# First raw-Bass version of a macaron layer: routed top-2 FFN with block-sorted gather and scatter, causal attention, and the same FFN again

A Trainium2 kernel in raw Bass, reviewed for correctness before it was run.

## The reference

~~~python
import numpy as np
import jax
import jax.numpy as jnp
def _softmax(x, axis=-1):
    return jax.nn.softmax(x, axis=axis)
def _gelu(x):
    return jax.nn.gelu(x, approximate=True)
def _silu(x):
    return jax.nn.silu(x)
def _sigmoid(x):
    return jax.nn.sigmoid(x)
def _layernorm(x, axis=-1, eps=1e-05):
    m = jnp.mean(x, axis=axis, keepdims=True)
    v = jnp.var(x, axis=axis, keepdims=True)
    return (x - m) / jnp.sqrt(v + eps)
def _scatter_add(tgt, idx, src, axis=0):
    return tgt.at[idx].add(src)
def _segment_sum(src, seg, n):
    return jax.ops.segment_sum(src, seg, n)
kernel_name = 'mk_macaron_d1_jaxref_r8_4761d8'
def setup_inputs(seed: int=0):
    np.random.seed(seed)
    _w = jnp.asarray
    def _L0_attn_setup():
        import jax, jax.numpy as jnp
        import numpy as np
        B, S, D = (2, 256, 256)
        H = 16
        HD = D // H
        key = jax.random.key(seed)
        ks = jax.random.split(key, 6)
        s = 1.0 / np.sqrt(D)
        return {'inputs': jax.random.normal(ks[0], (B, S, D), dtype=jnp.float32), 'w_q': jax.random.normal(ks[1], (D, D), dtype=jnp.float32) * s, 'w_k': jax.random.normal(ks[2], (D, D), dtype=jnp.float32) * s, 'w_v': jax.random.normal(ks[3], (D, D), dtype=jnp.float32) * s, 'w_o': jax.random.normal(ks[4], (D, D), dtype=jnp.float32) * s, 'b_o': jax.random.normal(ks[5], (D,), dtype=jnp.float32) * 0.02}
    _L0_attn_in = _L0_attn_setup()
    def _L0_ffn_setup():
        import jax, jax.numpy as jnp
        import numpy as np
        NUM_EXPERTS = 8
        TOP_K = 2
        key = jax.random.key(seed)
        ks = jax.random.split(key, 5)
        B, L, D, H = (2, 256, 256, 512)
        return {'layer_input': jax.random.normal(ks[0], (B, L, D), jnp.float32), 'router_weight': jax.random.normal(ks[1], (NUM_EXPERTS, D), jnp.float32) * 0.02, 'w_in': jax.random.normal(ks[2], (NUM_EXPERTS, 2 * H, D), jnp.float32) * 0.02, 'w_out': jax.random.normal(ks[3], (NUM_EXPERTS, D, H), jnp.float32) * 0.02, 'bias': jax.random.normal(ks[4], (D,), jnp.float32) * 0.02}
    _L0_ffn_in = _L0_ffn_setup()
    _d = {'L0_attn_inputs': _L0_attn_in['inputs'], 'L0_attn_w_q': _L0_attn_in['w_q'], 'L0_attn_w_k': _L0_attn_in['w_k'], 'L0_attn_w_v': _L0_attn_in['w_v'], 'L0_attn_w_o': _L0_attn_in['w_o'], 'L0_attn_b_o': _L0_attn_in['b_o'], 'L0_ffn_router_weight': _L0_ffn_in['router_weight'], 'L0_ffn_w_in': _L0_ffn_in['w_in'], 'L0_ffn_w_out': _L0_ffn_in['w_out'], 'L0_ffn_bias': _L0_ffn_in['bias']}
    _x0 = _d['L0_attn_inputs']
    _d['L0_attn_inputs'] = jax.random.normal(jax.random.fold_in(jax.random.key(seed), 1), (4, 256, 256), dtype=_x0.dtype)
    del _x0
    return _d
def reference(L0_attn_inputs, L0_attn_w_q, L0_attn_w_k, L0_attn_w_v, L0_attn_w_o, L0_attn_b_o, L0_ffn_router_weight, L0_ffn_w_in, L0_ffn_w_out, L0_ffn_bias):
    def _L0_attn_ref(inputs, w_q, w_k, w_v, w_o, b_o):
        import jax, jax.numpy as jnp
        import numpy as np
        B, S, D = (2, 256, 256)
        H = 16
        HD = D // H
        b, t, _ = inputs.shape
        q = (inputs @ w_q.T).reshape(b, t, H, HD)
        k = (inputs @ w_k.T).reshape(b, t, H, HD)
        v = (inputs @ w_v.T).reshape(b, t, H, HD)
        scores = jnp.einsum('bqhd,bkhd->bhqk', q, k)
        causal = jnp.triu(jnp.ones((t, t), dtype=bool), k=1)
        scores = jnp.where(causal, -jnp.inf, scores)
        scale = jnp.float32(t) ** 0.5
        attn = jax.nn.softmax(scores / scale, axis=-1)
        ctx = jnp.einsum('bhqk,bkhd->bqhd', attn, v).reshape(b, t, D)
        return ctx @ w_o.T + b_o
    def _L0_ffn_ref(layer_input, router_weight, w_in, w_out, bias):
        import jax, jax.numpy as jnp
        import numpy as np
        NUM_EXPERTS = 8
        TOP_K = 2
        B, L, D = layer_input.shape
        x = layer_input.reshape(-1, D)
        T = x.shape[0]
        logits = (x @ router_weight.T).astype(jnp.float32)
        top_vals, top_idx = jax.lax.top_k(logits, TOP_K)
        top_gates = jax.nn.softmax(top_vals, axis=1).astype(x.dtype)
        dense_gates = jnp.zeros((T, NUM_EXPERTS), x.dtype)
        dense_gates = dense_gates.at[jnp.arange(T)[:, None], top_idx].set(top_gates)
        def expert_step(acc, ew):
            wi, wo, g = ew
            h = x @ wi.T
            a, b = jnp.split(h, 2, axis=-1)
            o = jax.nn.silu(a) * b @ wo.T
            return (acc + g[:, None] * o, None)
        acc, _ = jax.lax.scan(expert_step, jnp.zeros_like(x), (w_in, w_out, dense_gates.T))
        return acc.reshape(B, L, D) + bias
    x = L0_attn_inputs
    x = x + 0.5 * _L0_ffn_ref(_layernorm(x, axis=-1), L0_ffn_router_weight, L0_ffn_w_in, L0_ffn_w_out, L0_ffn_bias)
    x = x + _L0_attn_ref(_layernorm(x, axis=-1), L0_attn_w_q, L0_attn_w_k, L0_attn_w_v, L0_attn_w_o, L0_attn_b_o)
    x = x + 0.5 * _L0_ffn_ref(_layernorm(x, axis=-1), L0_ffn_router_weight, L0_ffn_w_in, L0_ffn_w_out, L0_ffn_bias)
    return x
_drawn_inputs = setup_inputs
def setup_inputs(seed=0):
    import zlib
    import numpy as np
    out = dict(_drawn_inputs(seed))
    spreads = {}
    factors = {'L0_attn_b_o': 2.732,
     'L0_ffn_router_weight': 3.912,
     'L0_ffn_w_in': 3.387,
     'L0_ffn_w_out': 3.394}
    for name, (base, spread) in spreads.items():
        noise = np.random.default_rng([zlib.crc32(name.encode()), seed]).standard_normal(out[name].shape)
        drawn = base * np.exp(spread * noise) if base else spread * noise
        out[name] = jnp.asarray(drawn.astype(out[name].dtype))
    for name, factor in factors.items():
        out[name] = (out[name] * factor).astype(out[name].dtype)
    return out
~~~

## The kernel

A first version; none has passed the check yet.

The kernel keeps all weights in SBUF and runs norm, MoE FFN, attention and a second MoE FFN with hand-placed semaphores on five engines. Each FFN pass ranks the 2048 token-expert pairs with one-hot matmuls and packs them into 23 blocks of 128 rows, one expert per block. It gathers rows from a DRAM copy of the normalised input, runs the blocks through a software pipeline, scatters results to per-pair rows and combines them with the gates. Attention loops over the batch with masked per-head keys, an additive causal mask from an identity matmul, and a ones column in V for the softmax sums.

~~~python
from contextlib import ExitStack
import concourse.bass as bass
from concourse import mybir
ALU = mybir.AluOpType
ACT = mybir.ActivationFunctionType
F32 = mybir.dt.float32
F16 = mybir.dt.float16
BF16 = mybir.dt.bfloat16
I32 = mybir.dt.int32
AX_X = mybir.AxisListType.X
P = 128
BATCH, SEQ, D = 4, 256, 256
T = BATCH * SEQ
TILES = T // P
DK = D // P
E, TOPK, H = 8, 2, 512
HK = H // P
HEADS, HD = 16, 16
HPC = P // HD
VW = HD + 1
BLOCKS = (TOPK * T + E * (P - 1)) // P
EVEN, ODD = (BLOCKS + 1) // 2, BLOCKS // 2
PAIRS = TOPK * TILES
NEG = -1.0e30
EPS = 1e-5
def build(nc, x_in, wq_in, wk_in, wv_in, wo_in, bo_in, wr_in, win_in, wout_in, bias_in, out):
    with ExitStack() as ctx:
        def sb(name, shape, dt=F32):
            return ctx.enter_context(nc.sbuf_tensor(name, shape, dt))
        def sem(name):
            return ctx.enter_context(nc.semaphore(name))
        bank = [ctx.enter_context(nc.psum_tensor(f"bank{i}", [P, 512], F32)) for i in range(8)]
        xn_dram = nc.dram_tensor("xn_scratch", (T, D), F32, kind="Internal").ap()
        y_dram = nc.dram_tensor("y_scratch", (TOPK * T + BLOCKS * P, D), F32, kind="Internal").ap()
        w_in = sb("w_in", [P, E, DK, 2 * H])
        w_out = sb("w_out", [P, E, HK, D])
        wq, wk, wv, wo = (sb(n, [P, DK, D]) for n in ("wq", "wk", "wv", "wo"))
        wr = sb("wr", [P, DK, E])
        bias_half = sb("bias_half", [P, D])
        bo = sb("bo", [P, D])
        ident = sb("ident", [P, P])
        ident_b = sb("ident_b", [P, P], BF16)
        neg_mask = sb("neg_mask", [P, P], BF16)
        before = sb("before", [P, P], F16)
        ones = sb("ones", [P, P], F16)
        col = sb("col", [P, P])
        rev = sb("rev", [P, E])
        block_edge = sb("block_edge", [P, E])
        expert_before = sb("expert_before", [P, E, E])
        block_no = sb("block_no", [P, BLOCKS])
        pair_id = sb("pair_id", [P, PAIRS])
        trash_id = sb("trash_id", [P, BLOCKS])
        head_mask = sb("head_mask", [P, HPC])
        minus_half = sb("minus_half", [P, TILES])
        x = sb("x", [P, TILES, D])
        xn = sb("xn", [P, TILES, D])
        xnT = sb("xnT", [P, DK, T])
        stats = sb("stats", [P, TILES, 6])
        mv = sb("mv", [P, TILES, 2])
        var_eps = sb("var_eps", [P, TILES])
        rstd = sb("rstd", [P, TILES])
        logits = sb("logits", [P, TILES, E])
        logits2 = sb("logits2", [P, TILES, E])
        top = sb("top", [P, TOPK, TILES])
        hit = sb("hit", [P, TILES, E])
        first = sb("first", [P, TILES])
        choice = sb("choice", [P, TOPK, TILES, E])
        chosen = sb("chosen", [P, TILES, E], F16)
        gap = sb("gap", [P, TILES])
        e1 = sb("e1", [P, TILES])
        den = sb("den", [P, TILES])
        gate = sb("gate", [P, TOPK, TILES])
        over_edge = sb("over_edge", [P, E, E])
        n_blocks = sb("n_blocks", [P, E])
        first_block = sb("first_block", [P, E])
        end_block = sb("end_block", [P, E])
        place = sb("place", [P, TILES, E])
        placed = sb("placed", [P, TOPK, TILES, E])
        slot = sb("slot", [P, PAIRS])
        slot_i = sb("slot_i", [P, PAIRS], I32)
        row_i = sb("row_i", [P, PAIRS], I32)
        blk_i = sb("blk_i", [P, PAIRS], I32)
        row_hot = sb("row_hot", [P, PAIRS, P], F16)
        blk_hot = sb("blk_hot", [P, PAIRS, BLOCKS])
        blk_pair = sb("blk_pair", [P, PAIRS, BLOCKS], F16)
        pair_of = sb("pair_of", [P, BLOCKS])
        empty = sb("empty", [P, BLOCKS])
        wrap = sb("wrap", [P, BLOCKS])
        scatter_row = sb("scatter_row", [P, BLOCKS], I32)
        gather_row = sb("gather_row", [P, BLOCKS], I32)
        past = sb("past", [P, BLOCKS, E])
        block_expert_f = sb("block_expert_f", [P, BLOCKS])
        block_expert = sb("block_expert", [P, BLOCKS], I32)
        gather_now = [sb(f"gather_now{u}", [P, 1], I32) for u in range(2)]
        scatter_now = [sb(f"scatter_now{u}", [P, 1], I32) for u in range(2)]
        xb = [sb(f"xb{u}", [P, D]) for u in range(2)]
        xT = [sb(f"xT{u}", [P, DK, P]) for u in range(2)]
        sa = [sb(f"sa{u}", [P, H]) for u in range(2)]
        g = [sb(f"g{u}", [P, H]) for u in range(2)]
        gT = sb("gT", [P, HK, P])
        y = [sb(f"y{u}", [P, D]) for u in range(2)]
        y_in = sb("y_in", [P, TOPK, TILES, D])
        qT = sb("qT", [P, DK, SEQ])
        kT = sb("kT", [P, DK, SEQ])
        k_head = [sb(f"k_head{u}", [P, SEQ]) for u in range(4)]
        v = sb("v", [P, TILES, HEADS, VW])
        neg_max = [sb(f"neg_max{u}", [P, 2]) for u in range(4)]
        probs = [sb(f"probs{u}", [P, 3, P]) for u in range(3)]
        probsT = [sb(f"probsT{u}", [P, 3, P]) for u in range(2)]
        inv_sum = sb("inv_sum", [P, 2, HEADS])
        ctxv = sb("ctxv", [P, 2, HEADS, HD])
        ctxT = sb("ctxT", [P, DK, SEQ])
        x_loaded = [sem(f"x_loaded{i}") for i in range(2)]
        small_loaded = sem("small_loaded")
        attn_w_loaded = sem("attn_w_loaded")
        win_loaded = sem("win_loaded")
        xn_stored = sem("xn_stored")
        y_loaded = sem("y_loaded")
        out_stored = sem("out_stored")
        const_step = sem("const_step")
        const_ready = sem("const_ready")
        stats_done = sem("stats_done")
        mv_done = sem("mv_done")
        var_ready = sem("var_ready")
        rstd_ready = sem("rstd_ready")
        xn_ready = sem("xn_ready")
        xnT_in_psum = sem("xnT_in_psum")
        xnT_ready = sem("xnT_ready")
        bias_added = sem("bias_added")
        x_added = sem("x_added")
        logits_done = sem("logits_done")
        route_step = sem("route_step")
        chosen_ready = sem("chosen_ready")
        gap_ready = sem("gap_ready")
        e1_ready = sem("e1_ready")
        ranks_done = sem("ranks_done")
        hot_ready = sem("hot_ready")
        pairs_done = sem("pairs_done")
        plan_ready = sem("plan_ready")
        index_copied = sem("index_copied")
        gathered = [sem(f"gathered{u}") for u in range(2)]
        xT_in_psum = sem("xT_in_psum")
        xT_ready = sem("xT_ready")
        a_done = sem("a_done")
        b_done = sem("b_done")
        silu_done = sem("silu_done")
        g_done = sem("g_done")
        gT_in_psum = sem("gT_in_psum")
        gT_ready = sem("gT_ready")
        y_done = sem("y_done")
        y_copied = sem("y_copied")
        scattered = [sem(f"scattered{u}") for u in range(2)]
        v_done = sem("v_done")
        v_ready = sem("v_ready")
        q_done = sem("q_done")
        k_done = sem("k_done")
        q_ready = sem("q_ready")
        k_ready = sem("k_ready")
        k_head_ready = sem("k_head_ready")
        scores_done = sem("scores_done")
        max_done = sem("max_done")
        probs_ready = sem("probs_ready")
        probsT_done = sem("probsT_done")
        probsT_even = sem("probsT_even")
        probsT_odd = sem("probsT_odd")
        pv_done = sem("pv_done")
        inv_ready = sem("inv_ready")
        ctx_ready = sem("ctx_ready")
        ctxT_done = sem("ctxT_done")
        ctxT_ready = sem("ctxT_ready")
        o_done = sem("o_done")
        attn_added = sem("attn_added")
        block = ctx.enter_context(nc.Block())
        def bc(ap, axis, shape):
            return ap.unsqueeze(axis).to_broadcast(shape)
        x_rows = x_in.rearrange("b (j p) d -> p (b j) d", p=P)
        out_rows = out.rearrange("b (j p) d -> p (b j) d", p=P)
        xn_rows = xn_dram.rearrange("(i p) d -> p i d", p=P)
        y_rows = y_dram[0:TOPK * T, :].rearrange("(k i p) d -> p k i d", p=P, k=TOPK)
        @block.sync
        def _(sp):
            for half in range(2):
                rows = slice(half * TILES // 2, (half + 1) * TILES // 2)
                sp.dma_start(x[:, rows, :], x_rows[:, rows, :]).then_inc(x_loaded[half], 16)
            sp.dma_start(wr[:, :, :], wr_in.rearrange("(k p) e -> p k e", p=P)).then_inc(small_loaded, 16)
            sp.dma_start(bias_half[:, :], bias_in.partition_broadcast(P)).then_inc(small_loaded, 16)
            sp.dma_start(bo[:, :], bo_in.partition_broadcast(P)).then_inc(small_loaded, 16)
            for e in range(E):
                sp.dma_start(w_in[:, e, :, :], win_in[e].rearrange("(k p) n -> p k n", p=P)).then_inc(win_loaded, 16)
                sp.dma_start(w_out[:, e, :, :], wout_in[e].rearrange("(k p) n -> p k n", p=P)).then_inc(win_loaded, 16)
            for dst, src in ((wq, wq_in), (wk, wk_in), (wv, wv_in), (wo, wo_in)):
                sp.dma_start(dst[:, :, :], src.rearrange("(k p) n -> p k n", p=P)).then_inc(attn_w_loaded, 16)
            for f in range(2):
                sp.wait_ge(xn_ready, TILES * (2 * f + 1))
                sp.dma_start(xn_rows, xn[:, :, :]).then_inc(xn_stored, 16)
                sp.wait_ge(scattered[0], 16 * EVEN * (f + 1))
                sp.wait_ge(scattered[1], 16 * ODD * (f + 1))
                for i in range(0, TILES, 2):
                    for k in range(TOPK):
                        sp.dma_start(y_in[:, k, i:i + 2, :], y_rows[:, k, i:i + 2, :]).then_inc(y_loaded, 16)
            for i in range(0, TILES, 2):
                sp.wait_ge(x_added, TILES + i + 2)
                sp.dma_start(out_rows[:, i:i + 2, :], x[:, i:i + 2, :]).then_inc(out_stored, 16)
            sp.wait_ge(out_stored, 16 * TILES // 2)
        @block.gpsimd
        def _(pool):
            steps = [0]
            def then(ins):
                steps[0] += 1
                ins.then_inc(const_step, 1)
                pool.wait_ge(const_step, steps[0])
            def iota(t, pattern, base, mult):
                then(pool.iota(t, pattern, base=base, channel_multiplier=mult, allow_small_or_imprecise_dtypes=True))
            def select(t, pattern, base, mult, op, fill):
                then(pool.affine_select(out=t, in_=t, pattern=pattern, compare_op=op, fill=fill, base=base,
                                        channel_multiplier=mult))
            then(pool.memset(ident[:, :], 0.0))
            select(ident[:, :], [[-1, P]], 0, 1, ALU.not_equal, 1.0)
            then(pool.memset(minus_half[:, :], -0.5))
            iota(rev[:, :], [[-1, E]], E, 0)
            then(pool.memset(ones[:, :], 1.0))
            then(pool.memset(before[:, :], 1.0))
            select(before[:, :], [[1, P]], 0, -1, ALU.is_gt, 0.0)
            iota(block_edge[:, :], [[P, E]], 0, 0)
            then(pool.memset(expert_before[:, :, :], 1.0))
            select(expert_before[:, :, :], [[1, E], [-1, E]], 0, 0, ALU.is_gt, 0.0)
            iota(col[:, :], [[1, P]], 0, 0)
            iota(block_no[:, :], [[1, BLOCKS]], 0, 0)
            iota(pair_id[:, :].rearrange("p (k i) -> p k i", k=TOPK), [[T, TOPK], [P, TILES]], 1, 1)
            iota(trash_id[:, :], [[P, BLOCKS]], TOPK * T + 1, 1)
            then(pool.memset(neg_mask[:, :], 0.0))
            select(neg_mask[:, :], [[-1, P]], 0, 1, ALU.is_ge, NEG)
            then(pool.tensor_copy(ident_b[:, :], ident[:, :]))
            then(pool.memset(head_mask[:, :], 1.0))
            select(head_mask[:, :], [[-HD, HPC]], 0, 1, ALU.is_ge, 0.0)
            select(head_mask[:, :], [[HD, HPC]], HD - 1, -1, ALU.is_ge, 0.0)
            pool.memset(v[:, :, :, HD:VW], 1.0).then_inc(const_ready, 1)
            pool.wait_ge(small_loaded, 48)
            then(pool.tensor_scalar(bias_half[:, :], bias_half[:, :], 0.5, None, ALU.mult))
            def inverse_root(phase):
                pool.wait_ge(var_ready, phase + 1)
                pool.tensor_tensor(rstd[:, :], var_eps[:, :], minus_half[:, :], ALU.pow).then_inc(rstd_ready, 1)
            def add_bias(phase, b):
                pool.wait_ge(xn_ready, TILES * (phase + 1))
                pool.tensor_tensor(x[:, :, :], x[:, :, :], bc(b[:, :], 1, [P, TILES, D]), ALU.add)\
                    .then_inc(bias_added, 1)
            copies = [0]
            def copy_index(now, rows, j, count):
                pool.tensor_copy(now[:, :], rows[:, bass.ds(j, 1)]).then_inc(index_copied, 1)
                pool.wait_ge(index_copied, count)
            def gather(f, j, u, count):
                pool.wait_ge(xT_in_psum, f * BLOCKS + j - 1) if not isinstance(j, int) or j >= 2 else None
                copy_index(gather_now[u], gather_row, j, count)
                pool.indirect_dma_start(out=xb[u][:, :], out_offset=None, in_=xn_dram,
                                        in_offset=bass.IndirectOffsetOnAxis(ap=gather_now[u][:, :], axis=0))\
                    .then_inc(gathered[u], 16)
            def scatter(f, j, u, count):
                pool.wait_ge(y_copied, f * BLOCKS + j + 1)
                copy_index(scatter_now[u], scatter_row, j, count)
                pool.indirect_dma_start(out=y_dram, in_=y[u][:, :], in_offset=None,
                                        out_offset=bass.IndirectOffsetOnAxis(ap=scatter_now[u][:, :], axis=0))\
                    .then_inc(scattered[u], 16)
            def ffn(f):
                inverse_root(2 * f)
                add_bias(2 * f, bias_half)
                pool.wait_ge(plan_ready, f + 1)
                pool.wait_ge(xn_stored, 16 * (f + 1))
                if f:
                    pool.wait_ge(y_loaded, 16 * TILES * f)
                c = 2 * BLOCKS * f
                gather(f, 0, 0, c + 1)
                gather(f, 1, 1, c + 2)
                c += 2
                looped = (BLOCKS - 2) // 2 * 2
                with pool.Fori(0, looped, 2) as j:
                    for u in range(2):
                        gather(f, j + 2 + u, u, j * 2 + (c + 2 * u + 1))
                        scatter(f, j + u, u, j * 2 + (c + 2 * u + 2))
                c += 2 * looped
                for j in range(looped, BLOCKS):
                    if j + 2 < BLOCKS:
                        c += 1
                        gather(f, j + 2, j % 2, c)
                    c += 1
                    scatter(f, j, j % 2, c)
            ffn(0)
            inverse_root(1)
            add_bias(1, bo)
            with pool.Fori(0, BATCH) as b:
                pool.wait_ge(k_ready, b + 1)
                for h in range(HEADS):
                    if h >= 4:
                        pool.wait_ge(scores_done, b * HEADS + (h - 3))
                    else:
                        pool.wait_ge(scores_done, b * HEADS)
                    pool.tensor_scalar(k_head[h % 4][:, :], kT[:, h // HPC, :], head_mask[:, h % HPC:h % HPC + 1],
                                       None, ALU.mult).then_inc(k_head_ready, 1)
            ffn(1)
        @block.scalar
        def _(act):
            def turn_out(phase):
                for pair in range(TILES // 2):
                    act.wait_ge(xnT_in_psum, 4 * phase + pair + 1)
                    act.activation(xnT[:, :, pair * 256:(pair + 1) * 256],
                                   bank[pair % 2][:, :].rearrange("p (k t) -> p k t", k=DK), ACT.Copy)\
                        .then_inc(xnT_ready, 1)
            def copy_xT(f, j, u):
                act.wait_ge(xT_in_psum, f * BLOCKS + j + 1)
                act.wait_ge(b_done, f * BLOCKS + j - 1) if not isinstance(j, int) or j >= 2 else None
                act.activation(xT[u][:, :, :], bank[5][:, 0:D].rearrange("p (k t) -> p k t", k=DK), ACT.Copy)\
                    .then_inc(xT_ready, 1)
            def silu(f, j, u):
                act.wait_ge(a_done, f * BLOCKS + j + 1)
                act.wait_ge(g_done, f * BLOCKS + j - 1) if not isinstance(j, int) or j >= 2 else None
                act.activation(sa[u][:, :], bank[u][:, :], ACT.Silu).then_inc(silu_done, 1)
            def copy_y(f, j, u, scatters_before):
                act.wait_ge(y_done, f * BLOCKS + j + 1)
                act.wait_ge(scattered[u], scatters_before * 16)
                act.activation(y[u][:, :], bank[6][:, 0:D], ACT.Copy).then_inc(y_copied, 1)
            def ffn(f):
                turn_out(2 * f)
                act.wait_ge(gap_ready, f + 1)
                act.activation(e1[:, :], gap[:, :], ACT.Exp).then_inc(e1_ready, 1)
                base = (EVEN * f, ODD * f)
                copy_xT(f, 0, 0)
                silu(f, 0, 0)
                copy_xT(f, 1, 1)
                looped = (BLOCKS - 2) // 2
                with act.Fori(0, looped) as i:
                    for u in range(2):
                        silu(f, i * 2 + (u + 1), 1 - u)
                        copy_xT(f, i * 2 + (u + 2), u)
                        copy_y(f, i * 2 + u, u, i + base[u])
                for j in range(2 * looped, BLOCKS):
                    if j + 1 < BLOCKS:
                        silu(f, j + 1, 1 - j % 2)
                    if j + 2 < BLOCKS:
                        copy_xT(f, j + 2, j % 2)
                    copy_y(f, j, j % 2, j // 2 + base[j % 2])
            ffn(0)
            turn_out(1)
            act.wait_ge(const_ready, 1)
            for t in range(TILES):
                act.wait_ge(v_done, t + 1)
                act.activation(v[:, t, :, 0:HD], bank[t % 3][:, 0:D].rearrange("p (h d) -> p h d", h=HEADS), ACT.Copy)\
                    .then_inc(v_ready, 1)
            with act.Fori(0, BATCH) as b:
                act.wait_ge(q_done, b + 1)
                act.activation(qT[:, :, :], bank[7][:, :].rearrange("p (k t) -> p k t", k=DK), ACT.Copy,
                               scale=1.0 / SEQ ** 0.5).then_inc(q_ready, 1)
                for t in range(HEADS + 2):
                    if t < HEADS:
                        act.wait_ge(max_done, b * HEADS + (t + 1))
                        act.wait_ge(probsT_done, b * HEADS + max(t - 2, 0))
                        act.activation(probs[t % 3][:, 0, :], bank[t % 3][:, 0:P], ACT.Exp,
                                       bias=neg_max[t % 4][:, 0:1])
                        act.activation(probs[t % 3][:, 1:3, :], bank[t % 3][:, P:3 * P].rearrange("p (k t) -> p k t", k=2),
                                       ACT.Exp, bias=neg_max[t % 4][:, 1:2]).then_inc(probs_ready, 1)
                    if t >= 2 and t % 2:
                        h = t - 2
                        act.wait_ge(probsT_done, b * HEADS + (h + 1))
                        act.wait_ge(pv_done, b * HEADS + max(h - 1, 0))
                        act.activation(probsT[1][:, :, :], bank[4][:, 0:3 * P].rearrange("p (k t) -> p k t", k=3),
                                       ACT.Copy).then_inc(probsT_odd, 1)
                act.wait_ge(ctxT_done, b + 1)
                act.activation(ctxT[:, :, :], bank[7][:, :].rearrange("p (k t) -> p k t", k=DK), ACT.Copy)\
                    .then_inc(ctxT_ready, 1)
            ffn(1)
        @block.vector
        def _(dve):
            steps = [0]
            def then(ins):
                steps[0] += 1
                ins.then_inc(route_step, 1)
                dve.wait_ge(route_step, steps[0])
            def normalise(phase):
                for i in range(TILES):
                    if phase == 0 and i % (TILES // 2) == 0:
                        dve.wait_ge(x_loaded[i // (TILES // 2)], 16)
                    last = dve.bn_stats(stats[:, i, :], x[:, i, :])
                last.then_inc(stats_done, 1)
                dve.wait_ge(stats_done, phase + 1)
                for i in range(TILES):
                    last = dve.bn_aggr(mv[:, i, :], stats[:, i, :])
                last.then_inc(mv_done, 1)
                dve.wait_ge(mv_done, phase + 1)
                dve.tensor_scalar(var_eps[:, :], mv[:, :, 1], EPS, None, ALU.add).then_inc(var_ready, 1)
                dve.wait_ge(rstd_ready, phase + 1)
                if phase:
                    dve.wait_ge(xnT_in_psum, 4 * phase)
                for i in range(TILES):
                    dve.tensor_scalar(xn[:, i, :], x[:, i, :], mv[:, i, 0:1], rstd[:, i:i + 1], ALU.subtract, ALU.mult)\
                        .then_inc(xn_ready, 1)
            def route(f):
                te = [P, TILES, E]
                dve.wait_ge(logits_done, f + 1)
                then(dve.tensor_copy(logits[:, :, :], bank[7][:, 0:TILES * E].rearrange("p (i e) -> p i e", e=E)))
                for k, values in enumerate((logits, logits2)):
                    then(dve.tensor_reduce(top[:, k, :], values[:, :, :], AX_X, ALU.max))
                    then(dve.tensor_tensor(hit[:, :, :], values[:, :, :], bc(top[:, k, :], 2, te), ALU.is_equal))
                    then(dve.tensor_tensor(hit[:, :, :], hit[:, :, :], bc(rev[:, :], 1, te), ALU.mult))
                    then(dve.tensor_reduce(first[:, :], hit[:, :, :], AX_X, ALU.max))
                    then(dve.tensor_tensor(choice[:, k, :, :], bc(rev[:, :], 1, te), bc(first[:, :], 2, te), ALU.is_equal))
                    if k == 0:
                        then(dve.scalar_tensor_tensor(logits2[:, :, :], choice[:, 0, :, :], -3.0e38, logits[:, :, :],
                                                      ALU.mult, ALU.add))
                dve.tensor_tensor(chosen[:, :, :], choice[:, 0, :, :], choice[:, 1, :, :], ALU.add).then_inc(chosen_ready, 1)
                dve.tensor_tensor(gap[:, :], top[:, 1, :], top[:, 0, :], ALU.subtract).then_inc(gap_ready, 1)
                dve.wait_ge(ranks_done, f + 1)
                then(dve.tensor_tensor(over_edge[:, :, :], bc(bank[6][:, 0:E], 2, [P, E, E]),
                                       bc(block_edge[:, :], 1, [P, E, E]), ALU.is_gt))
                then(dve.tensor_reduce(n_blocks[:, :], over_edge[:, :, :], AX_X, ALU.add))
                then(dve.tensor_tensor(over_edge[:, :, :], expert_before[:, :, :], bc(n_blocks[:, :], 1, [P, E, E]), ALU.mult))
                then(dve.tensor_reduce(first_block[:, :], over_edge[:, :, :], AX_X, ALU.add))
                then(dve.tensor_tensor(end_block[:, :], first_block[:, :], n_blocks[:, :], ALU.add))
                then(dve.scalar_tensor_tensor(place[:, :, :], bc(first_block[:, :], 1, te), float(P),
                                              bank[4][:, 0:TILES * E].rearrange("p (i e) -> p i e", e=E),
                                              ALU.mult, ALU.add))
                for k in range(TOPK):
                    then(dve.tensor_tensor(placed[:, k, :, :], choice[:, k, :, :], place[:, :, :], ALU.mult))
                then(dve.tensor_reduce(slot[:, :].rearrange("p (k i) -> p k i", k=TOPK), placed[:, :, :, :], AX_X, ALU.add))
                then(dve.tensor_copy(slot_i[:, :], slot[:, :]))
                then(dve.tensor_scalar(row_i[:, :], slot_i[:, :], P - 1, None, ALU.bitwise_and))
                then(dve.tensor_scalar(blk_i[:, :], slot_i[:, :], 7, None, ALU.logical_shift_right))
                then(dve.tensor_tensor(blk_hot[:, :, :], bc(blk_i[:, :], 2, [P, PAIRS, BLOCKS]),
                                       bc(block_no[:, :], 1, [P, PAIRS, BLOCKS]), ALU.is_equal))
                then(dve.tensor_tensor(blk_pair[:, :, :], blk_hot[:, :, :], bc(pair_id[:, :], 2, [P, PAIRS, BLOCKS]), ALU.mult))
                dve.tensor_tensor(row_hot[:, :, :], bc(row_i[:, :], 2, [P, PAIRS, P]), bc(col[:, :], 1, [P, PAIRS, P]),
                                  ALU.is_equal).then_inc(hot_ready, 1)
                then(dve.tensor_tensor(past[:, :, :], bc(end_block[:, :], 1, [P, BLOCKS, E]),
                                       bc(block_no[:, :], 2, [P, BLOCKS, E]), ALU.is_le))
                then(dve.tensor_reduce(block_expert_f[:, :], past[:, :, :], AX_X, ALU.add))
                then(dve.tensor_scalar(block_expert[:, :], block_expert_f[:, :], float(E - 1), None, ALU.min))
                dve.wait_ge(pairs_done, f + 1)
                then(dve.tensor_copy(pair_of[:, :], bank[7][:, 0:BLOCKS]))
                then(dve.scalar_tensor_tensor(empty[:, :], pair_of[:, :], 0.0, trash_id[:, :], ALU.is_equal, ALU.mult))
                then(dve.scalar_tensor_tensor(scatter_row[:, :], pair_of[:, :], 1.0, empty[:, :], ALU.subtract, ALU.add))
                then(dve.tensor_scalar(wrap[:, :], pair_of[:, :], T + 0.5, -float(T), ALU.is_gt, ALU.mult))
                then(dve.scalar_tensor_tensor(wrap[:, :], pair_of[:, :], 1.0, wrap[:, :], ALU.subtract, ALU.add))
                dve.tensor_scalar(gather_row[:, :], wrap[:, :], 0.0, None, ALU.max).then_inc(plan_ready, 1)
                dve.wait_ge(e1_ready, f + 1)
                then(dve.tensor_scalar(den[:, :], e1[:, :], 1.0, None, ALU.add))
                then(dve.reciprocal(den[:, :], den[:, :]))
                then(dve.tensor_scalar(gate[:, 0, :], den[:, :], 0.5, None, ALU.mult))
                then(dve.tensor_tensor(gate[:, 1, :], gate[:, 0, :], e1[:, :], ALU.mult))
            def gated(f, j, u):
                dve.wait_ge(b_done, f * BLOCKS + j + 1)
                dve.wait_ge(silu_done, f * BLOCKS + j + 1)
                dve.wait_ge(gT_in_psum, f * BLOCKS + j - 1) if not isinstance(j, int) or j >= 2 else None
                dve.tensor_tensor(g[u][:, :], sa[u][:, :], bank[2 + u][:, :], ALU.mult).then_inc(g_done, 1)
            def copy_gT(f, j):
                dve.wait_ge(gT_in_psum, f * BLOCKS + j + 1)
                dve.wait_ge(y_done, f * BLOCKS + j)
                dve.tensor_copy(gT[:, :, :], bank[4][:, :].rearrange("p (c t) -> p c t", c=HK)).then_inc(gT_ready, 1)
            def ffn(f):
                normalise(2 * f)
                route(f)
                gated(f, 0, 0)
                looped = (BLOCKS - 2) // 2
                with dve.Fori(0, looped) as i:
                    for u in range(2):
                        copy_gT(f, i * 2 + u)
                        gated(f, i * 2 + (u + 1), 1 - u)
                for j in range(2 * looped, BLOCKS):
                    copy_gT(f, j)
                    if j + 1 < BLOCKS:
                        gated(f, j + 1, 1 - j % 2)
                dve.wait_ge(bias_added, 2 * f + 1)
                dve.wait_ge(y_loaded, 16 * TILES * (f + 1))
                for i in range(TILES):
                    then(dve.scalar_tensor_tensor(x[:, i, :], y_in[:, 0, i, :], gate[:, 0, i:i + 1], x[:, i, :],
                                                  ALU.mult, ALU.add))
                    ins = dve.scalar_tensor_tensor(x[:, i, :], y_in[:, 1, i, :], gate[:, 1, i:i + 1], x[:, i, :],
                                                   ALU.mult, ALU.add)
                    ins.then_inc(x_added, 1)
                dve.wait_ge(x_added, TILES * (f + 1))
            ffn(0)
            normalise(1)
            dve.wait_ge(bias_added, 2)
            with dve.Fori(0, BATCH) as b:
                dve.wait_ge(k_done, b + 1)
                dve.wait_ge(k_head_ready, b * HEADS)
                dve.tensor_copy(kT[:, :, :], bank[3][:, :].rearrange("p (k t) -> p k t", k=DK)).then_inc(k_ready, 1)
                for t in range(HEADS + 2):
                    if t < HEADS:
                        dve.wait_ge(scores_done, b * HEADS + (t + 1))
                        dve.wait_ge(probs_ready, b * HEADS + max(t - 3, 0))
                        dve.tensor_reduce(neg_max[t % 4][:, 0:1], bank[t % 3][:, 0:P], AX_X, ALU.max, negate=True)
                        dve.tensor_reduce(neg_max[t % 4][:, 1:2], bank[t % 3][:, P:3 * P], AX_X, ALU.max, negate=True)\
                            .then_inc(max_done, 1)
                    if t >= 2 and t % 2 == 0:
                        h = t - 2
                        dve.wait_ge(probsT_done, b * HEADS + (h + 1))
                        dve.wait_ge(pv_done, b * HEADS + max(h - 1, 0))
                        dve.tensor_copy(probsT[0][:, :, :], bank[3][:, 0:3 * P].rearrange("p (k t) -> p k t", k=3))\
                            .then_inc(probsT_even, 1)
                dve.wait_ge(pv_done, b * HEADS + HEADS)
                for qt in range(2):
                    cv = bank[5 + qt][:, 0:HEADS * VW].rearrange("p (h w) -> p h w", w=VW)
                    ins = dve.reciprocal(inv_sum[:, qt, :], cv[:, :, HD])
                ins.then_inc(inv_ready, 1)
                dve.wait_ge(inv_ready, b + 1)
                for qt in range(2):
                    cv = bank[5 + qt][:, 0:HEADS * VW].rearrange("p (h w) -> p h w", w=VW)
                    ins = dve.tensor_tensor(ctxv[:, qt, :, :], cv[:, :, 0:HD], bc(inv_sum[:, qt, :], 2, [P, HEADS, HD]),
                                            ALU.mult)
                ins.then_inc(ctx_ready, 1)
                dve.wait_ge(o_done, b + 1)
                rows = x[:, bass.ds(b * 2, 2), :]
                dve.tensor_tensor(rows, rows, bank[5][:, :].rearrange("p (q d) -> p q d", q=2), ALU.add)\
                    .then_inc(attn_added, 1)
            dve.wait_ge(attn_added, BATCH)
            ffn(1)
        @block.tensor
        def _(pe):
            def turn(phase):
                for pair in range(TILES // 2):
                    pe.wait_ge(xn_ready, TILES * phase + 2 * pair + 2)
                    if pair >= 2:
                        pe.wait_ge(xnT_ready, 4 * phase + pair - 1)
                    for k in range(DK):
                        for i in range(2):
                            at = k * 256 + i * P
                            last = pe.transpose(bank[pair % 2][:, at:at + P], xn[:, 2 * pair + i, k * P:(k + 1) * P],
                                                ident[:, :])
                    last.then_inc(xnT_in_psum, 1)
            def route(f):
                for i in range(TILES):
                    if i % 2 == 0:
                        pe.wait_ge(xnT_ready, 8 * f + i // 2 + 1)
                    for k in range(DK):
                        last = pe.matmul(bank[7][:, i * E:(i + 1) * E], xnT[:, k, i * P:(i + 1) * P], wr[:, k, :],
                                         start=(k == 0), stop=(k == DK - 1))
                last.then_inc(logits_done, 1)
                pe.wait_ge(chosen_ready, f + 1)
                flat = chosen[:, :, :].rearrange("p i e -> p (i e)")
                pe.matmul(bank[4][:, 0:TILES * E], before[:, :], flat, start=True, stop=False, skip_group_check=True)
                for i in range(TILES - 1):
                    left = TILES - 1 - i
                    pe.matmul(bank[4][:, (i + 1) * E:TILES * E].rearrange("p (i e) -> p i e", e=E), ones[:, :],
                              bc(chosen[:, i, :], 1, [P, left, E]), start=False, stop=(left == 1), skip_group_check=True)
                for i in range(TILES):
                    last = pe.matmul(bank[6][:, 0:E], ones[:, :], chosen[:, i, :], start=(i == 0), stop=(i == TILES - 1))
                last.then_inc(ranks_done, 1)
                pe.wait_ge(hot_ready, f + 1)
                for q in range(PAIRS):
                    last = pe.matmul(bank[7][:, 0:BLOCKS], row_hot[:, q, :], blk_pair[:, q, :], start=(q == 0),
                                     stop=(q == PAIRS - 1))
                last.then_inc(pairs_done, 1)
            def turn_block(f, j, u, gathers):
                pe.wait_ge(gathered[u], gathers * 16)
                pe.wait_ge(xT_ready, f * BLOCKS + j)
                for k in range(DK):
                    last = pe.transpose(bank[5][:, k * P:(k + 1) * P], xb[u][:, k * P:(k + 1) * P], ident[:, :])
                last.then_inc(xT_in_psum, 1)
            def expert(j):
                return pe.value_load(block_expert[0:1, bass.ds(j, 1)], min_val=0, max_val=E - 1)
            def project(f, j, u, half):
                if half == 0:
                    pe.wait_ge(xT_ready, f * BLOCKS + j + 1)
                    pe.wait_ge(silu_done, f * BLOCKS + j - 1) if not isinstance(j, int) or j >= 2 else None
                else:
                    pe.wait_ge(g_done, f * BLOCKS + j - 1) if not isinstance(j, int) or j >= 2 else None
                e = expert(j)
                for k in range(DK):
                    last = pe.matmul(bank[2 * half + u][:, :], xT[u][:, k, :],
                                     w_in[:, bass.ds(e, 1), k, half * H:(half + 1) * H],
                                     start=(k == 0), stop=(k == DK - 1))
                last.then_inc(b_done if half else a_done, 1)
            def turn_gated(f, j, u):
                pe.wait_ge(g_done, f * BLOCKS + j + 1)
                pe.wait_ge(gT_ready, f * BLOCKS + j)
                for c in range(HK):
                    last = pe.transpose(bank[4][:, c * P:(c + 1) * P], g[u][:, c * P:(c + 1) * P], ident[:, :])
                last.then_inc(gT_in_psum, 1)
            def combine(f, j):
                pe.wait_ge(gT_ready, f * BLOCKS + j + 1)
                pe.wait_ge(y_copied, f * BLOCKS + j)
                e = expert(j)
                for c in range(HK):
                    last = pe.matmul(bank[6][:, 0:D], gT[:, c, :], w_out[:, bass.ds(e, 1), c, :], start=(c == 0),
                                     stop=(c == HK - 1))
                last.then_inc(y_done, 1)
            def ffn(f):
                turn(2 * f)
                if f == 0:
                    pe.wait_ge(small_loaded, 48)
                route(f)
                pe.wait_ge(plan_ready, f + 1)
                pe.wait_ge(win_loaded, 32 * E)
                base = (EVEN * f, ODD * f)
                turn_block(f, 0, 0, base[0] + 1)
                project(f, 0, 0, 0)
                project(f, 0, 0, 1)
                turn_block(f, 1, 1, base[1] + 1)
                looped = (BLOCKS - 2) // 2
                with pe.Fori(0, looped) as i:
                    for u in range(2):
                        j = i * 2 + u
                        project(f, j + 1, 1 - u, 0)
                        turn_gated(f, j, u)
                        project(f, j + 1, 1 - u, 1)
                        turn_block(f, j + 2, u, i + (base[u] + 2))
                        combine(f, j)
                for j in range(2 * looped, BLOCKS):
                    u = j % 2
                    if j + 1 < BLOCKS:
                        project(f, j + 1, 1 - u, 0)
                    turn_gated(f, j, u)
                    if j + 1 < BLOCKS:
                        project(f, j + 1, 1 - u, 1)
                    if j + 2 < BLOCKS:
                        turn_block(f, j + 2, u, base[u] + j // 2 + 2)
                    combine(f, j)
            pe.wait_ge(const_step, 2)
            pe.wait_ge(const_ready, 1)
            ffn(0)
            turn(1)
            pe.wait_ge(attn_w_loaded, 64)
            pe.wait_ge(xnT_ready, 8)
            for t in range(TILES):
                if t >= 3:
                    pe.wait_ge(v_ready, t - 2)
                for k in range(DK):
                    last = pe.matmul(bank[t % 3][:, 0:D], xnT[:, k, t * P:(t + 1) * P], wv[:, k, :], start=(k == 0),
                                     stop=(k == DK - 1))
                last.then_inc(v_done, 1)
            pe.wait_ge(v_ready, TILES)
            with pe.Fori(0, BATCH) as b:
                pe.wait_ge(ctxT_ready, b)
                pe.wait_ge(probsT_even, b * (HEADS // 2))
                for w, to, signal in ((wq, bank[7], q_done), (wk, bank[3], k_done)):
                    for c in range(DK):
                        for k in range(DK):
                            last = pe.matmul(to[:, c * SEQ:(c + 1) * SEQ], w[:, k, c * P:(c + 1) * P],
                                             xnT[:, k, bass.ds(b * SEQ, SEQ)], start=(k == 0), stop=(k == DK - 1))
                    last.then_inc(signal, 1)
                pe.wait_ge(q_ready, b + 1)
                for t in range(HEADS + 3):
                    if t < HEADS:
                        c = t // HPC
                        s = bank[t % 3]
                        pe.wait_ge(k_head_ready, b * HEADS + (t + 1))
                        pe.wait_ge(probs_ready, b * HEADS + max(t - 2, 0))
                        pe.matmul(s[:, 0:P], qT[:, c, 0:P], k_head[t % 4][:, 0:P], start=True, stop=False)
                        pe.matmul(s[:, 0:P], ident_b[:, :], neg_mask[:, :], start=False, stop=True)
                        pe.matmul(s[:, P:3 * P], qT[:, c, P:SEQ], k_head[t % 4][:, :], start=True, stop=False)
                        pe.matmul(s[:, 2 * P:3 * P], ident_b[:, :], neg_mask[:, :], start=False, stop=True)\
                            .then_inc(scores_done, 1)
                    if 2 <= t < HEADS + 2:
                        h = t - 2
                        pe.wait_ge(probs_ready, b * HEADS + (h + 1))
                        if h < 2:
                            pe.wait_ge(k_ready, b + 1)
                        if h % 2:
                            pe.wait_ge(probsT_odd, b * (HEADS // 2) + h // 2)
                        else:
                            pe.wait_ge(probsT_even, b * (HEADS // 2) + h // 2)
                        for i in range(3):
                            last = pe.transpose(bank[3 + h % 2][:, i * P:(i + 1) * P], probs[h % 3][:, i, :], ident[:, :])
                        last.then_inc(probsT_done, 1)
                    if t >= 3:
                        h = t - 3
                        pr = probsT[h % 2]
                        if h % 2:
                            pe.wait_ge(probsT_odd, b * (HEADS // 2) + h // 2 + 1)
                        else:
                            pe.wait_ge(probsT_even, b * (HEADS // 2) + h // 2 + 1)
                        if h == 0:
                            pe.wait_ge(attn_added, b)
                        at = slice(h * VW, (h + 1) * VW)
                        v0, v1 = v[:, bass.ds(b * 2, 1), h, :], v[:, bass.ds(b * 2 + 1, 1), h, :]
                        pe.matmul(bank[5][:, at], pr[:, 0, :], v0, start=True, stop=True)
                        pe.matmul(bank[6][:, at], pr[:, 1, :], v0, start=True, stop=False)
                        pe.matmul(bank[6][:, at], pr[:, 2, :], v1, start=False, stop=True).then_inc(pv_done, 1)
                pe.wait_ge(ctx_ready, b + 1)
                for c in range(DK):
                    for qt in range(2):
                        heads = ctxv[:, qt, c * HPC:(c + 1) * HPC, :].rearrange("p h d -> p (h d)")
                        last = pe.transpose(bank[7][:, c * SEQ + qt * P:c * SEQ + (qt + 1) * P], heads, ident[:, :])
                last.then_inc(ctxT_done, 1)
                pe.wait_ge(ctxT_ready, b + 1)
                for qt in range(2):
                    for c in range(DK):
                        last = pe.matmul(bank[5][:, qt * D:(qt + 1) * D], ctxT[:, c, qt * P:(qt + 1) * P], wo[:, c, :],
                                         start=(c == 0), stop=(c == DK - 1))
                last.then_inc(o_done, 1)
            ffn(1)
def kernel(**inputs):
    import numpy as np
    import concourse.bacc as bacc
    from concourse.bass_utils import run_bass_kernel_spmd
    def lay(name, turned=False):
        a = np.asarray(inputs[name])
        return np.ascontiguousarray(np.swapaxes(a, -1, -2) if turned else a)
    arrays = {
        "x": lay("L0_attn_inputs"),
        "wq_t": lay("L0_attn_w_q", True),
        "wk_t": lay("L0_attn_w_k", True),
        "wv_t": lay("L0_attn_w_v", True),
        "wo_t": lay("L0_attn_w_o", True),
        "bo": lay("L0_attn_b_o"),
        "wr_t": lay("L0_ffn_router_weight", True),
        "win_t": lay("L0_ffn_w_in", True),
        "wout_t": lay("L0_ffn_w_out", True),
        "bias": lay("L0_ffn_bias"),
    }
    nc = bacc.Bacc("TRN2", target_bir_lowering=False, num_devices=1)
    ins = [nc.dram_tensor(f"in_{n}", a.shape, F32, kind="ExternalInput").ap() for n, a in arrays.items()]
    out = nc.dram_tensor("out", (BATCH, SEQ, D), F32, kind="ExternalOutput").ap()
    build(nc, *ins, out)
    return run_bass_kernel_spmd(nc, [{f"in_{n}": a for n, a in arrays.items()}], core_ids=[0]).results[0]["out"]
~~~

## The check

The check is the build for the chip, then a run in the instruction-level simulator with its race detector on. The run must end, and the outputs must be finite and agree with the reference within bounds. The ways it can end:

A. it passes
B. a data race: two accesses to the same memory (SBUF, PSUM or DRAM) that nothing orders, a PSUM bank conflict among them
C. a semaphore race: a wait that different increments can meet, or an increment or clear that is not ordered with a wait and can change what the wait sees
D. deadlock or hang: instructions wait on each other for ever, whether the build finds the cycle, the simulator stops, or the run times out
E. NaN or inf turns up in an output or on the way
F. wrong values: finite, but they differ from the reference by more than the check allows
G. a read of memory that was never written or still holds another tile's data, or an access out of bounds
H. the build refuses the kernel: no space, an operand or instruction that the hardware rules do not allow, or a check of the builder such as low-precision accumulation
I. the chip stops the program with an error

## The review, before the run

**FFN pipeline (23 blocks, 20 looped, 3 peeled).**
- `xb[u]`: gather j waits `xT_in_psum` ≥ j-1, so block j-2 is already transposed. This also proves the DMA is done with `gather_now[u]`.
- `xT[u]` is guarded by `b_done` ≥ j-1, `sa[u]` by `g_done` ≥ j-1, and `g[u]` by `gT_in_psum` ≥ j-1.
- Bank 5 is held by `xT_ready` ≥ j, bank 4 by `gT_ready` ≥ j, and bank 6 by `y_copied` ≥ j. Banks 0/1 use `silu_done` and banks 2/3 use `g_done`.
- `y[u]` and `scatter_now[u]` are guarded by `scattered[u]`. The bases 12f and 11f match EVEN and ODD, and block 22 waits for 11 earlier even scatters.
- `index_copied` counts 2 + 40 + 1 + 3 = 46 = 2·BLOCKS per pass.
- Tracing j = 0, 1, 20, 21 and 22 across PE, ACT, DVE and Pool finds no cycle.
- Each gather or scatter semaphore has one DMA in flight. Shared load semaphores are waited on only at full totals: 48, 64, 256, and 128 per pass for `y_loaded`.

**Routing.**
- The block bound (2048+1016)//128 = 23 is right, and an expert gets at most 8 blocks.
- `before` counts earlier rows, and the `ones` matmuls add earlier tiles.
- `pair_id` peaks at 2048, which is exact in fp16.
- Empty slots gather row 0 and scatter to unique rows 2048..4991 of a 4992-row tensor. Every row later read is written once.
- The first-index tie break through `rev` matches top_k. The 0.5 is folded into `gate` and `bias_half`.

**Between phases.**
- The `xn` rewrite waits `xnT_in_psum`. The earlier DMA read of `xn` is ordered through `xn_stored`, the scatters and `y_loaded`.
- Pool's bias add waits for all `xn_ready`; DVE waits `bias_added` before its own update of `x`.
- DVE reaches the Pool constants through `logits_done`, since PE waited on `const_ready`.
- Dependent DVE steps wait through `then` or a named semaphore.

**Attention.**
- Scores use banks t%3, released by `probs_ready` ≥ t-2. `neg_max` (4 deep), `probs` (3 deep), `probsT` (2 deep) and `k_head` (4 deep) have matching counts.
- Bank 3 serves K and then the even transposes, under `k_ready` and `probsT_even`. Bank 7 serves Q and then ctxT, under `q_ready` and `ctxT_ready`.
- Bank 5 is reused for the output projection after `ctx_ready`, and by the next batch after `attn_added`.
- The mask direction, the 1/16 scale and the head offsets are correct. Masked entries are finite and their exp is 0.

**Space.** The SBUF tensors sum to about 208,770 bytes per partition, against about 208 KiB usable by the Trainium skill's "SBUF — State Buffer". It fits with about 4 KB spare.

**Least trusted place.** The second score tile opens `s[:, P:3 * P]` with `start=True, stop=False`, then closes only `s[:, 2 * P:3 * P]` with `stop=True`. Columns P:2P never get their own stop.

The rank matmuls have the same partial shape but pass `skip_group_check=True`; this one does not. By the Trainium skill's "PSUM — Partial Sum Buffer", the start covers the whole bank and the stop flag does nothing on silicon, so the values are right. A group check that tracks columns rather than the bank could still refuse it.

**Second doubt.** Scatters 20 and 21, and 21 and 22, are unordered and each names all of `y_dram` as output. Their real rows are disjoint, so only a detector that ignores the indices would report a race.

**Smaller doubts.** These are `[P, 1, 512]` moving operands against a `[P, 512]` output, Pool `pow` in `tensor_tensor`, and mixed int/float compares on DVE. A top-2 flip in the second router from fp32 noise is possible but rare over 1024 tokens.

No missing wait or wrong count was found.

Chances: A 48%, B 13%, C 4%, D 4%, E 2%, F 5%, G 4%, H 19%, I 1%.

Forecast: A

## The result

The version passed the check.

## Why

The check shows that the build, the run, the race detector and the comparison all accept this version. Only one run is shown and no part was left out of it, so the reasons below are read from the code.

**Tight rings in attention.** The waits sit exactly at the buffer depth.
- `neg_max[t % 4]` was last read by the exp of head t-4. DVE waits `probs_ready, b * HEADS + max(t - 3, 0)`, so that exp is done.
- `probs[t % 3]` was last read by the transposes of head t-3, and ACT waits `probsT_done, b * HEADS + max(t - 2, 0)`.
- `k_head` was last read by the scores of head h-4, and Pool waits `scores_done, b * HEADS + (h - 3)`.

One less in the `k_head` wait would let Pool's write overlap a read. The other two counts are also implied by the scores of head t, which PE issues only after waiting `probs_ready, b * HEADS + max(t - 2, 0)` and, in its own order, after the transposes of head t-3. The `b * HEADS` base makes the first heads of a batch wait for the whole batch before.

**Block pipeline.** From j = 2 on, gather j waits until `xT_in_psum` counts j-1 blocks of the pass, the last of them block j-2, so `xb[u]` has been transposed before it is refilled. `copy_y` waits `scattered[u], scatters_before * 16` before it overwrites `y[u]`. The bases `EVEN * f` and `ODD * f` are 12 and 11 in the second pass. With 23 blocks, a shared base would be wrong for one parity: too low and the wait is one scatter short, too high and nobody can meet it. Each parity has its own semaphore with one transfer in flight, so no other DMA can fill its count.

**DRAM reuse between passes.** Pool's `pool.wait_ge(y_loaded, 16 * TILES * f)` keeps second-pass scatters off rows still being loaded. SP waits on both `scattered` totals before its loads. It starts the second store of `xn` only after that, when every first-pass gather is over.

**PSUM accumulation.** The rank sum in bank 4 opens once, with a matmul over all 64 columns, and every later matmul has `start=False`. A second `start=True` there would clear the bits, and that matmul would overwrite the sum in its own columns. In bank 6 each head's start clears the bits but not the data of finished heads, and its accumulating pair runs back to back.

**Indices.** Pair ids run from 1 to 2048, exact in fp16, so 0 can mean an empty slot. Empty slots gather row 0 through `ALU.max` with 0.0 and scatter to rows 2048 to 4991 of 4992. Each real row is written once in each pass.

**Residual order.** `add_bias` waits `xn_ready, TILES * (phase + 1)`, so the bias enters `x` only after the norm has read it. DVE waits `bias_added` before its own update.

**Not settled.** Scatters 20 and 21, and 21 and 22, are unordered, and each names `y_dram` as output. The pass shows that this was not reported. It does not show whether the detector follows the row indices or treats such transfers more loosely. Nor does it show how the group check treats `s[:, P:3 * P]` closed by `s[:, 2 * P:3 * P]`; it shows only that this form is accepted. The numeric margin and the distance of the second router from a top-2 flip were not printed.

## On a chip

A chip run (not run) would still have to show that `Silu`, `Exp` and the Pool `pow` keep the values within bounds: the Trainium skill's "ScalarE: Activation LUTs" describes fitted cubics with an error budget per function, and nothing shown covers `pow`. Small differences before the second router could change a top-2 choice; that rests on the code alone.

## The review in hindsight

The forecast was right. What decided it was counting each ring against its wait: `index_copied` at 46 per pass, the 12 and 11 scatter bases, and the depths of `neg_max`, `probs`, `probsT` and `k_head`. All of these hold on a recount.

The review ranked the unclosed columns P:2P of the second score tile as the place of least trust. It argued correctly that the values would be right, and left open only whether a check would refuse the form. The run closes that for this exact form. For the build and the simulator it likewise closes the doubts about the `[P, 1, 512]` operands, Pool `pow` and the mixed integer and float compares.

The SBUF total also holds on a recount. Adding the declared tensors gives 208,524 bytes per partition before any padding, and rounding each tensor up to a multiple of 32 bytes gives 208,768, which agrees with the review's figure of about 208,770. The conclusion of about 4 KB to spare stands.

The review also said of the routing, "Every row later read is written once." That sentence explains why the overlapping scatters do no harm to the values, and it could have been tied to the scatter doubt more directly.

## What to carry to other kernels

In a hand-synchronised pipeline, write beside each ring the last reader of the slot and the count that proves it is done, then check that count at the first trips, at the peeled tail and in a second pass with its base. Give each transfer in flight its own semaphore, or wait on a shared one only at the full total, and, when an odd number of blocks alternates between two buffers, give each parity its own base. Where several matmuls accumulate into one PSUM bank, check that no other start on the same bank and quadrant falls between a group's first and last matmul.
